# Two residual bottlenecks: local self-attention, then a Winograd 3x3 convolution

A Trainium2 kernel in Tile, and a series of changes to it. Each change is traced through the code, then its result is given.

The kernel runs 16 images of 1024 channels and 32x32 pixels through a bottleneck with 3x3 local self-attention, then through a bottleneck whose 3x3 convolution is done in Winograd form for four images at a time. The list `stages` fixes the order of the TensorE work, and the object `Side` slips Vector work (the weight transform, `attend` and `transform`) between those parts by two estimated clocks, `tensor` and `vector`. ScalarE evacuates PSUM with activations and writes each residual into PSUM as a seed, and DMAs through DRAM rooms change the layout between channel-major and head-major tiles. Every SBUF tile comes from a tagged pool with a fixed number of slots, and with all of them held a new tile waits until an older tile of its tag has seen its last access. Reads and writes of tiles are tracked, and the build places the semaphore waits between engines and DMAs from them.

## The inputs

The reference program's inputs, by name, type and shape:

~~~text
x: float32 [16, 1024, 32, 32]
L0_conv_w_conv1: float32 [256, 1024]
L0_conv_bn1_s: float32 [256]
L0_conv_bn1_b: float32 [256]
L0_conv_wq: float32 [256, 256]
L0_conv_bnq_s: float32 [256]
L0_conv_bnq_b: float32 [256]
L0_conv_wk: float32 [256, 256]
L0_conv_bnk_s: float32 [256]
L0_conv_bnk_b: float32 [256]
L0_conv_wv: float32 [256, 256]
L0_conv_bnv_s: float32 [256]
L0_conv_bnv_b: float32 [256]
L0_conv_pos_h: float32 [256, 3, 1]
L0_conv_pos_w: float32 [256, 1, 3]
L0_conv_bnatt_s: float32 [256]
L0_conv_bnatt_b: float32 [256]
L0_conv_w_conv3: float32 [1024, 256]
L0_conv_bn3_s: float32 [1024]
L0_conv_bn3_b: float32 [1024]
L1_conv_w1: float32 [256, 1024, 1, 1]
L1_conv_w2: float32 [256, 256, 3, 3]
L1_conv_w3: float32 [1024, 256, 1, 1]
L1_conv_g1: float32 [256]
L1_conv_b1: float32 [256]
L1_conv_m1: float32 [256]
L1_conv_v1: float32 [256]
L1_conv_g2: float32 [256]
L1_conv_b2: float32 [256]
L1_conv_m2: float32 [256]
L1_conv_v2: float32 [256]
L1_conv_g3: float32 [1024]
L1_conv_b3: float32 [1024]
L1_conv_m3: float32 [1024]
L1_conv_v3: float32 [1024]
~~~

## The kernel

This version passes the check below.

~~~python
from contextlib import ExitStack
import concourse.bass as bass
import concourse.tile as tile
from concourse import mybir
from concourse._compat import with_exitstack
from concourse.ap import AP
F32 = mybir.dt.float32
AF = mybir.ActivationFunctionType
ALU = mybir.AluOpType
AX = mybir.AxisListType
P = 128
B, C, H, W = 16, 1024, 32, 32
HW = H * W
WID = 256
NC = C // P
NW = WID // P
HALF = HW // 2
HROWS = H // 2
KK = 9
HEAD_DIM = 8
EPS = 1e-5
RELU = AF.Relu
CHUNKS = 8
NJ = 4
JROWS = H // NJ
JPIX = JROWS * W
PW = W + 2
HALO = (JROWS + 2) * PW
NPOS = 4
G = P // HEAD_DIM
NH = NW * G
NI = 6
NK = 4
TR = H // 4
TILES = TR * TR
_PARAMS = [
    ("L0_conv_bn1_s", NW), ("L0_conv_bn1_b", NW),
    ("L0_conv_bnq_s", NW), ("L0_conv_bnq_b", NW),
    ("L0_conv_bnk_s", NW), ("L0_conv_bnk_b", NW),
    ("L0_conv_bnv_s", NW), ("L0_conv_bnv_b", NW),
    ("L0_conv_bnatt_s", NW), ("L0_conv_bnatt_b", NW),
    ("L0_conv_bn3_s", NC), ("L0_conv_bn3_b", NC),
    ("L1_conv_g1", NW), ("L1_conv_g2", NW), ("L1_conv_g3", NC),
    ("L1_conv_b1", NW), ("L1_conv_b2", NW), ("L1_conv_b3", NC),
    ("L1_conv_m1", NW), ("L1_conv_m2", NW), ("L1_conv_m3", NC),
    ("L1_conv_v1", NW), ("L1_conv_v2", NW), ("L1_conv_v3", NC),
    ("L0_conv_pos_h", 3 * NW), ("L0_conv_pos_w", 3 * NW),
]
_COL = {}
_NPAR = 0
for _n, _k in _PARAMS:
    _COL[_n] = _NPAR
    _NPAR += _k
_NBN = NW + NW + NC
@with_exitstack
def sa_bottleneck_kernel(ctx: ExitStack, tc: tile.TileContext, x, w1t, wqkvt, w3t, u1t, u2t, u3t, params, out):
    nc = tc.nc
    ctx.enter_context(tc.manual_schedule())
    const = ctx.enter_context(tc.tile_pool(name="const", bufs=1))
    wpool = ctx.enter_context(tc.tile_pool(name="wpool", bufs=6))
    xpool = ctx.enter_context(tc.tile_pool(name="xpool", bufs=CHUNKS))
    hpool = ctx.enter_context(tc.tile_pool(name="hpool", bufs=5))
    apool = ctx.enter_context(tc.tile_pool(name="apool", bufs=1))
    ppool = ctx.enter_context(tc.tile_pool(name="ppool", bufs=2))
    zpool = ctx.enter_context(tc.tile_pool(name="zpool", bufs=3))
    psum = ctx.enter_context(tc.tile_pool(name="psum", bufs=4, space=bass.MemoryType.PSUM))
    dram = ctx.enter_context(tc.tile_pool(name="dram", bufs=1, space=bass.MemoryType.DRAM))
    par = const.tile([P, _NPAR], F32, tag="par", name="par")
    nc.scalar.dma_start(par, params)
    uw = dram.tile([NI, 3, P, NW, 2, WID], F32, tag="uw", name="uw")
    ws = dram.tile([2, 2, P, NW, C // 2], F32, tag="ws", name="ws")
    COLUMNS = (1, 3, 2, 4, 0, 5)
    ROWS = ((1, 2), (3, 4), (0, 5))
    queue, pieces, last_use = [], {}, {}
    def source(name, half):
        if name[0] == "U":
            return uw[int(name[1]), half]
        if name in ("w3", "u3"):
            return ws[name == "u3", half]
        if name[1] == "1":
            src = {"w1": w1t, "u1": u1t}[name].rearrange("(c p) n -> p c n", p=P)
            return src[:, half * NC // 2 : (half + 1) * NC // 2]
        at = {"wqk": slice(0, 2 * WID), "wv": slice(2 * WID, 3 * WID)}[name]
        return wqkvt.rearrange("(c p) n -> p c n", p=P)[:, :, at]
    def more_weights():
        if not queue:
            return
        key = name, of, half = queue.pop(0)
        t = wpool.tile([P, HW], F32, tag="w", name=f"{name}{half}_{of[0]}")
        src = source(name, half)
        n, k = src.shape[-1], 1
        for d in src.shape[1:-1]:
            k *= d
        view = t[:, : k * n].rearrange("p (c n) -> p c n", n=n)
        if len(src.shape) == 4:
            view = t.rearrange("p (m j o) -> p m j o", m=NW, j=2)
        if of[1] == 0 and name == "w1":
            for c in range(k):
                nc.sync.dma_start(view[:, c], src[:, c])
        else:
            nc.sync.dma_start(view, src)
        pieces[key] = view
    def done_with(key):
        if last_use[key] == now[0]:
            more_weights()
    now = [0]
    def col(name, j, n=1):
        return par[:, _COL[name] + j : _COL[name] + j + n]
    def bn_block(name):
        return par[:, _COL[name] : _COL[name] + _NBN]
    bn_inv = const.tile([P, _NBN], F32, tag="bn_inv", name="bn_inv")
    bn_sh = const.tile([P, _NBN], F32, tag="bn_sh", name="bn_sh")
    bn_a = const.tile([P, _NBN], F32, tag="bn_a", name="bn_a")
    bn_r = const.tile([P, _NBN], F32, tag="bn_r", name="bn_r")
    bn_t = const.tile([P, _NBN], F32, tag="bn_t", name="bn_t")
    nc.vector.tensor_scalar(bn_a, bn_block("L1_conv_v1"), EPS, None, ALU.add)
    nc.scalar.activation(bn_r, bn_a, AF.Sqrt)
    nc.vector.reciprocal(bn_t, bn_r)
    nc.vector.tensor_mul(bn_t, bn_t, bn_a)
    nc.vector.tensor_add(bn_t, bn_t, bn_r)
    nc.vector.tensor_scalar(bn_t, bn_t, 0.5, None, ALU.mult)
    nc.vector.reciprocal(bn_r, bn_t)
    nc.vector.tensor_mul(bn_inv, bn_r, bn_block("L1_conv_g1"))
    nc.vector.tensor_mul(bn_t, bn_inv, bn_block("L1_conv_m1"))
    nc.vector.tensor_sub(bn_sh, bn_block("L1_conv_b1"), bn_t)
    members = const.tile([P, G], F32, tag="members", name="members")
    nc.gpsimd.memset(members, 1.0)
    for base, sign in ((0, 1), (HEAD_DIM - 1, -1)):
        nc.gpsimd.affine_select(
            out=members,
            in_=members,
            compare_op=ALU.is_ge,
            fill=0.0,
            base=base,
            pattern=[[-sign * HEAD_DIM, G]],
            channel_multiplier=sign,
        )
    offsets = const.tile([P, NW, NPOS], F32, tag="offsets", name="offsets")
    pos = const.tile([P, NW, G, NPOS], F32, tag="pos", name="pos")
    for n in range(NW):
        for half, name in enumerate(("L0_conv_pos_h", "L0_conv_pos_w")):
            nc.vector.tensor_tensor(
                offsets[:, n, 2 * half : 2 * half + 2],
                col(name, 3 * n, 2),
                col(name, 3 * n + 2).to_broadcast([P, 2]),
                ALU.subtract,
            )
        nc.vector.tensor_tensor(
            pos[:, n],
            members.unsqueeze(2).to_broadcast([P, G, NPOS]),
            offsets[:, n].unsqueeze(1).to_broadcast([P, G, NPOS]),
            ALU.mult,
        )
    ones = const.tile([P, P], F32, tag="ones", name="ones")
    nc.gpsimd.memset(ones, 1.0)
    eye = const.tile([P, P], F32, tag="eye", name="eye")
    nc.gpsimd.affine_select(
        out=eye, in_=ones, compare_op=ALU.is_equal, fill=0.0, base=0, pattern=[[-1, P]], channel_multiplier=1
    )
    kp = const.tile([P, NW, H + 2, PW], F32, tag="kp", name="kp")
    nc.gpsimd.memset(kp, 0.0)
    vh = const.tile([P, NW * (H + 2), PW], F32, tag="vh", name="vh")
    scaled = {}
    def load_scaled():
        rooms = vh.rearrange("p r w -> p (r w)"), hpool.tile([P, 2 * HW], F32, tag="h", name="scaled")
        for which, src in enumerate((w3t, u3t)):
            for half in range(2):
                at = rooms[which][:, half * HW :][:, :HW].rearrange("p (n o) -> p n o", n=NW)
                nc.scalar.dma_start(at, src.rearrange("(n p) o -> p n o", p=P)[:, :, halves(half)])
                scaled[which, half] = at
    def clear_hidden():
        nc.gpsimd.memset(vh, 0.0)
    def scale_weights(which):
        scale = (col("L0_conv_bn3_s", 0, NC), bn_inv[:, 2 * NW : 2 * NW + NC])[which]
        row = psum.tile([P, C], F32, tag="ps", name="row")
        diag = zpool.tile([P, HW], F32, tag="z", name="diag")
        nc.vector.tensor_tensor(
            diag.rearrange("p (o m) -> p o m", m=P),
            eye.unsqueeze(1).to_broadcast([P, NC, P]),
            scale.unsqueeze(2).to_broadcast([P, NC, P]),
            ALU.mult,
        )
        for half in range(2):
            nc.tensor.matmul(row[:, halves(half)], ones, diag[:, halves(half)], start=True, stop=True)
        for half in range(2):
            t = scaled[which, half]
            nc.vector.tensor_tensor(
                t, t, row[:, halves(half)].unsqueeze(1).to_broadcast([P, NW, HALF]), ALU.mult
            )
            nc.sync.dma_start(ws[which, half], t)
    taps = []
    def load_taps():
        n = 3 * WID
        for m, (tag, shape) in enumerate((("e", [P, KK, JPIX]), ("bnv", [P, HEAD_DIM, HALO]))):
            t = apool.tile(shape, F32, tag=tag, name="g").rearrange("p a b -> p (a b)")
            g = [t[:, i * n : (i + 1) * n] for i in range(3)]
            for i in range(3):
                nc.scalar.dma_start(g[i], u2t[m * P : (m + 1) * P, i * n : (i + 1) * n])
            taps.append(g)
    def winograd_weights():
        n = 3 * WID
        first, second = (ppool.tile([P, 4 * HW], F32, tag="t", name="g") for _ in range(2))
        one, two, three = first[:, : 2 * HW], first[:, 2 * HW :], second[:, : 2 * HW]
        def sums(dst, a, s, t0, t1):
            nc.scalar.activation(t0, a[1], AF.Identity, scale=-1 / 6)
            nc.scalar.activation(t1, a[1], AF.Identity, scale=1 / 12)
            nc.vector.tensor_add(s, a[0], a[2])
            for to, op in zip(dst[1:3], (ALU.add, ALU.subtract)):
                nc.vector.scalar_tensor_tensor(to, s, -1 / 6, t0, ALU.mult, op)
            nc.vector.scalar_tensor_tensor(s, a[0], 0.25, a[2], ALU.mult, ALU.add)
            for to, op in zip(dst[3:5], (ALU.add, ALU.subtract)):
                nc.vector.scalar_tensor_tensor(to, s, 1 / 6, t1, ALU.mult, op)
            nc.scalar.activation(dst[0], a[0], AF.Identity, scale=0.25)
            if dst[5] is not None:
                nc.scalar.activation(dst[5], a[2], AF.Identity)
        def along(m, i, row):
            t = hpool.tile([P, 2 * HW], F32, tag="h", name="u")[:, : NI * WID]
            u = t.rearrange("p (j o) -> p j o", j=NI)
            small = three[:, 2 * n :].rearrange("p (j o) -> p j o", o=WID)
            sums(
                [u[:, COLUMNS.index(j)] for j in range(NI)],
                [row[:, j * WID : (j + 1) * WID] for j in range(3)],
                small[:, 0], small[:, 1], one[:, 2 * n : 2 * n + WID],
            )
            nc.sync.dma_start(uw[i, :, :, m].rearrange("k p j o -> p k (j o)"), t.rearrange("p (k n) -> p k n", k=3))
        for m, g in enumerate(taps):
            rows_ = [one[:, :n], one[:, n : 2 * n], two[:, :n], two[:, n : 2 * n], three[:, :n]]
            s, t = three[:, n : 2 * n], second[:, 2 * HW :]
            sums(rows_ + [None], g, s, t[:, :n], t[:, n : 2 * n])
            yield 6.0
            for i, row in enumerate(rows_ + [g[2]]):
                along(m, i, row)
                yield 3.0
    def inside(t, n):
        return t[:, n, 1 : 1 + H, 1 : 1 + W]
    def rows(ap):
        return ap.rearrange("p (r w) -> p r w", w=W)
    def halves(half):
        return slice(half * HALF, (half + 1) * HALF)
    loads, loaded, stored, credits, freed = [], {}, {}, [CHUNKS], []
    def more_loads():
        while credits[0] and loads:
            kind, b, c = loads[0]
            if kind == "V":
                if forms.get(b, 0) < NK:
                    return
                src = form_room(b)[c].rearrange("p k n -> p (k n)")
            elif kind == "r":
                if (b, c) not in stored:
                    return
                src = stored[b, c]
            else:
                src = x[b, c * P : (c + 1) * P, :]
            t = xpool.tile([P, HW], F32, tag="x", name=f"{kind}_{b}_{c}".translate(str.maketrans(" ,", "__", "()")))
            (nc.scalar if kind == "x" and b == 0 else nc.gpsimd).dma_start(t, src)
            loaded[loads.pop(0)] = t
            credits[0] -= 1
    def free(late):
        if late:
            freed.append(1)
            credits[0] += len(freed) - 1
            del freed[1:]
        else:
            credits[0] += 1 + len(freed)
            freed.clear()
        more_loads()
    def piece(name, half):
        return name, owner[now[0], name, half], half
    def reduce_part(c, ps, src, name):
        key = piece(name, c * 2 // NC)
        wt = pieces[key]
        for n in range(NW):
            for half in range(2):
                nc.tensor.matmul(
                    ps[n][:, halves(half)],
                    wt[:, c % (NC // 2), n * P : (n + 1) * P],
                    src[:, halves(half)],
                    start=(c == 0),
                    stop=(c == NC - 1),
                )
        if c % (NC // 2) == NC // 2 - 1:
            done_with(key)
    def two_sums():
        return [psum.tile([P, HW], F32, tag="ps", name="ps") for _ in range(NW)]
    class Expand:
        def __init__(self, name, b, kind, shift):
            self.name, self.b, self.kind, self.shift = name, b, kind, shift
            self.ahead, self.tiles = {}, {}
        def seed(self, o):
            ps = psum.tile([P, HW], F32, tag="ps", name="ps")
            t = self.tiles[o] = loaded.pop((self.kind, self.b, o))
            nc.scalar.activation(ps, t, AF.Identity)
            self.ahead[o] = ps
        def products(self, o):
            key = piece(self.name, o * 2 // NC)
            for half in range(2):
                for n in range(NW):
                    nc.tensor.matmul(
                        self.ahead[o][:, halves(half)],
                        pieces[key][:, n, o % (NC // 2) * P :][:, :P],
                        self.src[:, n, halves(half)],
                        start=False,
                        stop=(n == NW - 1),
                        skip_group_check=True,
                    )
            if o % (NC // 2) == NC // 2 - 1:
                done_with(key)
        def result(self, o, to):
            t = self.tiles.pop(o)
            nc.scalar.activation(t, self.ahead.pop(o), RELU, bias=self.shift(o), scale=1.0)
            nc.scalar.dma_start(to, t)
            return t
    sums = {}
    def expand(name, b):
        if (name, b) not in sums:
            sums[name, b] = (
                Expand(name, b, "s", lambda o: col("L0_conv_bn3_b", o))
                if name == "w3"
                else Expand(name, b, "r", lambda o: bn_sh[:, 2 * NW + o : 2 * NW + o + 1])
            )
        return sums[name, b]
    hidden, projected, attended = {}, {}, {}
    CHUNK, RELAY, EXP, LATE = 3.43, 13.0, 3.0, 30.0
    def by_quarter(name, b, width, per):
        t = dram.tile([NJ, NW, P * per // HEAD_DIM, width], F32, tag=f"{name}{b}", name=name)
        return t.rearrange("j n c w -> n c j w"), t.rearrange("j n (g d) w -> (j n g) (d w)", d=per)
    def project(b):
        h = hidden.pop(b)
        def conv(which, n):
            ps = psum.tile([P, HW], F32, tag="ps", name="ps")
            name, at = ("wqk", which * WID) if which < 2 else ("wv", 0)
            key, at = piece(name, 0), at + n * P
            for half in range(2):
                for m in range(NW):
                    nc.tensor.matmul(
                        ps[:, halves(half)],
                        pieces[key][:, m, at : at + P],
                        h[:, m, halves(half)],
                        start=(m == 0),
                        stop=(m == NW - 1),
                    )
            if n == NW - 1 and which:
                done_with(key)
            return ps
        def norm(dst, src, name, n, func):
            nc.scalar.activation(
                dst, src, func,
                bias=col(f"L0_conv_{name}_b", n), scale=col(f"L0_conv_{name}_s", n),
            )
        def halo(name, which, func):
            room, backs[name] = by_quarter(name, b, HALO, HEAD_DIM)
            for n in range(NW):
                norm(inside(kp, n), rows(conv(which, n)), name, n, func)
                block = kp[:, n]
                nc.sync.dma_start(
                    room[n], AP(block.tensor, block.offset, [block.ap[0], [JROWS * PW, NJ], [1, HALO]])
                )
                yield CHUNK
        backs = relaid[b] = {}
        q = hpool.tile([P, NW, HW], F32, tag="h", name=f"q_{b}")
        room, backs["q"] = by_quarter("q", b, JPIX, HEAD_DIM)
        for n in range(NW):
            norm(q[:, n, :], conv(0, n), "bnq", n, RELU)
            nc.sync.dma_start(room[n], q[:, n, :].rearrange("p (j w) -> p j w", j=NJ))
            yield CHUNK
        def positions():
            ps = psum.tile([P, HW], F32, tag="ps", name="ps")
            for half in range(2):
                for n in range(NW):
                    nc.tensor.matmul(
                        ps[n * G * NPOS : (n + 1) * G * NPOS, halves(half)],
                        pos[:, n].rearrange("p g t -> p (g t)"),
                        q[:, n, halves(half)],
                        start=True,
                        stop=True,
                    )
            by_offset = q[:, 0, :]
            nc.scalar.activation(by_offset, ps, AF.Identity)
            room, backs["pos"] = by_quarter("pos", b, JPIX, NPOS)
            by_offset = by_offset.rearrange("p (j w) -> p j w", j=NJ)
            for n in range(NW):
                nc.sync.dma_start(room[n], by_offset[n * G * NPOS : (n + 1) * G * NPOS])
        for n, cost in enumerate(halo("bnk", 1, RELU)):
            if n == 0:
                yield cost
                positions()
                yield 1.9
            else:
                side.add(b)
                written.add(("qk", b))
                relay("qk", b)
                yield cost
        for n, cost in enumerate(halo("bnv", 2, AF.Identity)):
            if n:
                written.add(("v", b))
                relay("v", b)
            yield cost
    relaid, written, room_for, come = {}, set(), {("qk", 0), ("v", 0)}, {}
    def relay(what, b):
        if not ((what, b) in written and (what, b) in room_for):
            return
        come[what, b] = max(side.vector, side.tensor) if b else side.tensor
        moved, backs = projected.setdefault(b, {}), relaid[b]
        if what == "qk":
            shapes = (("q", "qc", [HEAD_DIM, JPIX]), ("bnk", "bnk", [HEAD_DIM, HALO]), ("pos", "pc", [NPOS, JPIX]))
        else:
            shapes = (("bnv", "bnv", [HEAD_DIM, HALO]),)
        for name, tag, shape in shapes:
            t = apool.tile([P] + shape, F32, tag=tag, name=f"{tag}_{b}")
            nc.gpsimd.dma_start(t.rearrange("p d w -> p (d w)"), backs[name])
            moved[name] = t.rearrange("p d (r w) -> p d r w", w=PW) if shape[1] == HALO else t
    def make_room(what, b):
        room_for.add((what, b))
        relay(what, b)
    def by_row(t):
        return t.rearrange("p d (r w) -> p d r w", w=W)
    def logits(b):
        qc, kc = (projected[b][name] for name in ("q", "bnk"))
        e = apool.tile([P, KK, JPIX], F32, tag="e", name=f"e_{b}")
        t = ppool.tile([P, 2, HEAD_DIM, JPIX], F32, tag="t", name="prod")
        for k in range(0, KK, 2):
            of = min(2, KK - k)
            for two in range(of):
                i, j = divmod(k + two, 3)
                nc.vector.tensor_tensor(
                    by_row(t[:, two]), by_row(qc), kc[:, :, i : i + JROWS, j : j + W], ALU.mult
                )
            yield 2.3 * of
            u = t[:, :of]
            nc.vector.tensor_add(u[:, :, 0:4], u[:, :, 0:4], u[:, :, 4:8])
            nc.vector.tensor_add(u[:, :, 0:2], u[:, :, 0:2], u[:, :, 2:4])
            nc.vector.tensor_add(e[:, k : k + of, :], u[:, :, 0], u[:, :, 1])
            yield 2.3 * of
        pc = projected[b]["pos"]
        by_tap = e.rearrange("p (i j) n -> p i j n", i=3)
        shape = [P, 2, 3, JPIX]
        part = by_tap[:, 0:2]
        nc.vector.tensor_tensor(part, part, pc[:, 0:2].unsqueeze(2).to_broadcast(shape), ALU.add)
        shape = [P, 3, 2, JPIX]
        part = by_tap[:, :, 0:2]
        nc.vector.tensor_tensor(part, part, pc[:, 2:4].unsqueeze(1).to_broadcast(shape), ALU.add)
        yield 3.5
        mx = apool.tile([P, JPIX], F32, tag="mx", name="mx")
        nc.vector.tensor_reduce(mx, e.rearrange("p k n -> p n k"), AX.X, ALU.max)
        yield 2.7
        nc.vector.tensor_tensor(e, e, mx.unsqueeze(1).to_broadcast([P, KK, JPIX]), ALU.subtract)
        yield 2.6
        yield lambda: nc.scalar.activation(e, e, AF.Exp)
        make_room("qk", b + 1)
        se = apool.tile([P, JPIX], F32, tag="mx", name="se")
        t = zpool.tile([P, 4, JPIX], F32, tag="z", name="tree")
        nc.vector.tensor_add(t, e[:, 0:4, :], e[:, 4:8, :])
        nc.vector.tensor_add(t[:, 0:2, :], t[:, 0:2, :], t[:, 2:4, :])
        nc.vector.tensor_add(se, t[:, 0, :], t[:, 1, :])
        nc.vector.tensor_add(se, se, e[:, 8, :])
        nc.vector.reciprocal(se, se)
        yield 3.9
        weights_of[b] = e, se
    weights_of = {}
    def weighted(b):
        e, se = weights_of.pop(b)
        vc = projected.pop(b)["bnv"]
        both = ppool.tile([P, 2, HEAD_DIM, JPIX], F32, tag="t", name="acc")
        acc, t = both[:, 0], both[:, 1]
        def term(k, dst):
            i, j = divmod(k, 3)
            nc.vector.tensor_tensor(
                by_row(dst),
                rows(e[:, k, :]).unsqueeze(1).to_broadcast([P, HEAD_DIM, JROWS, W]),
                vc[:, :, i : i + JROWS, j : j + W],
                ALU.mult,
            )
        term(0, acc)
        yield 2.3
        for k in range(1, KK):
            term(k, t)
            nc.vector.tensor_add(acc, acc, t)
            yield 4.6
        nc.vector.tensor_mul(acc, acc, se.unsqueeze(1).to_broadcast([P, HEAD_DIM, JPIX]))
        summed[b], back = by_quarter("a", b, JPIX, HEAD_DIM)
        nc.sync.dma_start(back, acc.rearrange("p d w -> p (d w)"))
        make_room("v", b + 1)
        side.ready[b] = side.vector + 2.3 + RELAY
        fetch_attended()
        yield 2.3
    summed, next_fused = {}, [0]
    def fetch_attended():
        b = next_fused[0]
        if b in summed and b not in attended and b not in relu_done:
            a = attended[b] = hpool.tile([P, NW, HW], F32, tag="h", name=f"a_{b}")
            for n in range(NW):
                nc.sync.dma_start(a[:, n, :].rearrange("p (j w) -> p j w", j=NJ), summed[b][n])
            side.ready[b] = max(side.ready[b], side.tensor + 8.0)
    def finish_attended(b):
        if b in relu_done:
            return
        relu_done.add(b)
        for n in range(NW):
            nc.scalar.activation(
                attended[b][:, n, :], attended[b][:, n, :], RELU,
                bias=col("L0_conv_bnatt_b", n), scale=col("L0_conv_bnatt_s", n),
            )
    relu_done = set()
    def attend(b):
        yield from logits(b)
        yield "v"
        yield from weighted(b)
    forms, form_rooms = {}, {}
    def form_room(b):
        b -= b % NK
        if b not in form_rooms:
            t = dram.tile([NI, 3, P, NK, TILES * NW * 2], F32, tag=f"v{b}", name="v")
            form_rooms[b] = {(i, two): t[i, two] for i in range(NI) for two in range(3)}
        return form_rooms[b]
    def transform(b):
        lines = NW * (H + 2)
        def scaled_sum(to, a, by, b):
            nc.vector.scalar_tensor_tensor(to, a, by, b, ALU.mult, ALU.add)
        def first_two(to, d):
            scaled_sum(to[0], d[2], -4.0, d[4])
            scaled_sum(to[1], d[1], -4.0, d[3])
            nc.vector.tensor_tensor(to[0], to[0], to[1], ALU.add)
            scaled_sum(to[1], to[1], -2.0, to[0])
        def next_two(to, d):
            nc.vector.tensor_tensor(to[0], d[4], d[2], ALU.subtract)
            nc.vector.tensor_tensor(to[1], d[3], d[1], ALU.subtract)
            scaled_sum(to[0], to[1], 2.0, to[0])
            scaled_sum(to[1], to[1], -4.0, to[0])
        def outer_two(to, d):
            for i in range(2):
                scaled_sum(to[i], d[i + 2], -5.0, d[i + 4])
                scaled_sum(to[i], d[i], 4.0, to[i])
        pairs = ((first_two, (1, 2)), (next_two, (3, 4)), (outer_two, (0, 5)))
        t = ppool.tile([P, 4 * HW], F32, tag="t", name="form")[:, : NI * TR * lines]
        t = t.rearrange("p (j c l) -> p j c l", j=NI, c=TR)
        cols = [AP(vh.tensor, vh.offset + j, [vh.ap[0], [PW, lines], [4, TR]]) for j in range(NI)]
        for make, two in pairs:
            at = [COLUMNS.index(j) for j in two]
            make([t[:, a].rearrange("p c l -> p l c") for a in at], cols)
            yield 2.9
        room = form_room(b)
        t = t.rearrange("p j c (m r) -> p (j c m) r", m=NW)
        for make, two in pairs:
            v = [zpool.tile([P, HW], F32, tag="z", name="v")[:, : NI * TILES * NW] for _ in two]
            make(
                [u.rearrange("p (l r) -> p l r", r=TR) for u in v],
                [t[:, :, i : i + 4 * TR - 3 : 4] for i in range(NI)],
            )
            for i, u in zip(two, v):
                u = u.rearrange("p (k n) -> p k n", k=3)
                whole = form_rooms[b - b % NK][i, 0]
                nc.sync.dma_start(
                    AP(
                        whole.tensor, whole[:, b % NK].offset,
                        [[NK * TILES * NW * 2, P], [P * NK * TILES * NW * 2, 3], [1, TILES * NW * 2]],
                    ),
                    u,
                )
            yield 4.5
        forms[b - b % NK] = forms.get(b - b % NK, 0) + 1
        more_loads()
    def winograd_conv(b):
        ys = [hpool.tile([P, NW, HW], F32, tag="h", name=f"y_{b + k}") for k in range(NK)]
        for k in range(NK):
            hidden_one[b + k] = ys[k]
        place = [
            [y.rearrange("p n (r four w) -> p four (n r) w", four=4, w=W)[:, r] for r in range(4)] for y in ys
        ]
        acc, ones, twos, z = {}, {}, {}, {}
        room = ppool.tile([P, 4 * HW], F32, tag="t", name="z")
        def products(i, two):
            if i not in acc:
                acc[i] = psum.tile([P, 2, NK, NW, TILES], F32, tag="ps", name="ps")
            key = piece(f"U{i}", two)
            v = loaded.pop(("V", b, (i, two))).rearrange("p (k j c m r) -> p j m k r c", k=NK, j=2, c=TR, m=NW)
            for at in range(2):
                start = two == 0 or (two == 2 and at == 1)
                for n in range(NW):
                    for m in range(NW):
                        nc.tensor.matmul(
                            acc[i][:, at, :, n, :],
                            pieces[key][:, m, at, n * P : (n + 1) * P],
                            v[:, at, m],
                            start=(start and m == 0 and n == 0),
                            stop=(m == NW - 1),
                            skip_group_check=True,
                        )
            done_with(key)
            free(False)
        def pair(t):
            return t.rearrange("p (a n) -> p a n", a=2)
        def bank(i, at):
            return acc[i][:, at].rearrange("p k n t -> p (k n t)")
        def copied(i, of, by):
            t = of[i] = zpool.tile([P, HW], F32, tag="z", name="z")
            nc.scalar.activation(t, acc[i].rearrange("p a k n t -> p (a k n t)"), AF.Identity, scale=by)
        def scaled_sum(to, a, by, b):
            nc.vector.scalar_tensor_tensor(to, a, by, b, ALU.mult, ALU.add)
        def along(i):
            nc.vector.tensor_tensor(ones[i], ones[i], twos[i], ALU.subtract)
            z[i] = room[:, (i + 1) % 2 * 2 * HW :][:, : 2 * HW]
            to = z[i].rearrange("p (n c) -> p c n", c=4)
            d, s = pair(ones[i]), pair(twos[i])
            scaled_sum(to[:, 1], d[:, 1], 2.0, d[:, 0])
            scaled_sum(to[:, 3], d[:, 1], 8.0, d[:, 0])
            scaled_sum(to[:, 2], s[:, 1], 4.0, s[:, 0])
            return 3.4
        def last(i):
            to = z[i].rearrange("p (n c) -> p c n", c=4)
            nc.vector.tensor_tensor(to[:, 0], pair(twos[i])[:, 1], bank(i, 0), ALU.add)
            nc.vector.tensor_tensor(to[:, 3], to[:, 3], bank(i, 1), ALU.add)
            def of_image(i, k):
                return z[i][:, k * NW * HW // 4 :][:, : NW * HW // 4].rearrange("p (l w) -> p l w", w=W)
            if i in (1, 3):
                return 1.4
            if i == 2:
                for k in range(NK):
                    nc.vector.tensor_tensor(place[k][0], of_image(1, k), of_image(2, k), ALU.add)
                    nc.vector.tensor_tensor(place[k][1], of_image(1, k), of_image(2, k), ALU.subtract)
                return 7.0
            if i == 4:
                nc.vector.tensor_tensor(z[3], z[3], z[4], ALU.add)
                scaled_sum(z[4], z[4], -2.0, z[3])
                for k in range(NK):
                    for r, j, four in ((0, 3, 4.0), (1, 4, 8.0)):
                        scaled_sum(place[k][r + 2], of_image(j, k), four, place[k][r])
                        scaled_sum(place[k][r], of_image(j, k), float(r + 1), place[k][r])
                return 17.0
            r = 0 if i == 0 else 3
            for k in range(NK):
                nc.vector.tensor_tensor(place[k][r], of_image(i, k), place[k][r], ALU.add)
            return 4.2
        for one, two in ROWS:
            for part in range(3):
                for i in (one, two):
                    products(i, part)
                    if part == 0:
                        copied(i, ones, 2.0)
                    elif part == 1:
                        copied(i, twos, 1.0)
                        side.other(along(i))
                    else:
                        side.other(last(i))
                    yield CHUNK
    hidden_one = {}
    def finish_winograd(b):
        y = hidden_one[b]
        for n in range(NW):
            nc.scalar.activation(
                y[:, n, :], y[:, n, :], RELU,
                bias=bn_sh[:, NW + n : NW + n + 1], scale=bn_inv[:, NW + n : NW + n + 1],
            )
    class Side:
        def __init__(self):
            self.tensor, self.vector = 30.0, 20.0
            self.jobs, self.firsts, self.exp, self.ready = [], [], None, {}
        def add(self, b):
            self.jobs.append({"b": b, "parts": attend(b), "needs": "qk", "at": 0.0})
        def first(self, parts, at, late):
            self.firsts.append({"parts": parts, "at": at, "late": late})
        def begins(self):
            other, at = None, 1e6
            if self.jobs:
                other = self.jobs[0]
                what = other["needs"], other["b"]
                at = max(self.vector, other["at"], come[what] + RELAY if what in come else 1e6)
                if self.exp:
                    at = max(at, self.exp[0] + EXP)
            if self.firsts:
                job = self.firsts[0]
                if job.get("begun") or self.vector > job["late"] or max(self.vector, job["at"]) < at:
                    return job, max(self.vector, job["at"])
            return other, at
        def step(self):
            job, self.vector = self.begins()
            if self.exp and ("needs" in job or self.exp[0] < self.tensor):
                self.fire()
            cost = next(job["parts"], "end")
            if cost == "end":
                (self.jobs if "needs" in job else self.firsts).remove(job)
            elif "needs" not in job:
                job["begun"] = True
                self.vector += cost
            elif cost == "v":
                job["needs"] = cost
            elif callable(cost):
                self.exp = self.vector, cost
                if job["b"] == 0:
                    self.fire()
            else:
                self.vector += cost
        def fire(self):
            at, exp = self.exp
            exp()
            self.exp = None
            self.jobs[0]["at"] = max(at, self.tensor) + EXP
        def run(self):
            while True:
                if self.exp and self.exp[0] < self.tensor:
                    self.fire()
                if self.begins()[1] >= self.tensor:
                    return
                self.step()
        def passes(self, us, leave=True):
            self.tensor += us
            if leave:
                self.run()
        def other(self, us):
            self.vector = max(self.vector, self.tensor) + us
        def finish(self, b):
            while any(job["b"] == b for job in self.jobs):
                if self.exp and not self.firsts:
                    self.tensor = max(self.tensor, self.exp[0])
                    self.fire()
                self.step()
        def finish_firsts(self):
            while self.firsts:
                self.step()
        def until(self, us):
            self.tensor = max(self.tensor, us)
            self.run()
    side = Side()
    stages = []
    for text in (
        "P0 P1 P2 P3 F0 P4 F1 P5 P6 F2 P7 F3 C8 Q8 W0 V8 U0 U1 U2 U3",
        "F4 P9 F5 P10 F6 F7 C11 Q11 W4 V11 U4 U5 U6 U7",
        "F8 P12 F9 P13 F10 F11 C14 Q14 W8 V14 U8 U9 U10:0123",
        "F12 P15 F13 F14 F15 U10:4567 U11:012345 W12 U11:67 U12 U13 U14 U15",
    ):
        for word in text.split():
            b, _, of = word[1:].partition(":")
            for letter in "CQV" if word[0] == "P" else word[0]:
                kind = {"C": "conv1", "Q": "qk", "V": "v", "F": "fused", "W": "wino", "U": "u3"}[letter]
                stages.append((kind, int(b), [int(o) for o in of] or range(NC)))
    def weights_of_stage(kind, b, of):
        if kind == "conv1":
            return [("w1", half) for half in range(2)]
        if kind == "qk":
            return [("wqk", 0)]
        if kind == "v":
            return [("wv", 0)]
        if kind == "fused":
            return [("w3", 0), ("u1", 0), ("w3", 1), ("u1", 1)]
        if kind == "wino":
            return [(f"U{i}", part) for two in ROWS for part in range(3) for i in two]
        if kind == "u3":
            return [("u3", half) for half in sorted({o * 2 // NC for o in of})]
        return []
    owner, near = {}, {}
    for at, (kind, b, of) in enumerate(stages):
        for name, half in weights_of_stage(kind, b, of):
            before, whose = near.get((name, half), (-9, b))
            if at - before > 3 or name in ("w3", "u1"):
                whose = (b, at)
                queue.append((name, whose, half))
            owner[at, name, half] = whose
            near[name, half] = at, whose
            last_use[name, whose, half] = at
        if kind == "wino":
            loads += [("V", b, (i, part)) for two in ROWS for part in range(3) for i in two]
        else:
            loads += [
                (what, b, c)
                for c in of
                for what in {"conv1": ["x"], "fused": ["s"], "u3": ["r"]}.get(kind, [])
            ]
    projections = {}
    def first_conv(b):
        ps = two_sums()
        for c in range(NC):
            reduce_part(c, ps, loaded.pop(("x", b, c)), "w1")
            free(False)
            if c == NC - 1:
                h = hidden[b] = hpool.tile([P, NW, HW], F32, tag="h", name=f"h_{b}")
                for n in range(NW):
                    nc.scalar.activation(
                        h[:, n, :], ps[n], RELU, bias=col("L0_conv_bn1_b", n), scale=col("L0_conv_bn1_s", n)
                    )
            yield CHUNK
    def hidden_rows(n):
        return vh[:, n * (H + 2) + 1 :][:, :H, 1 : 1 + W]
    def fused(b, then):
        side.finish(b)
        fetch_attended()
        side.until(side.ready[b])
        finish_attended(b)
        conv3 = expand("w3", b)
        conv3.src = attended.pop(b)
        following = [(conv3, o) for o in range(2, NC)] + then
        done, ps = {}, None
        for o in range(NC + 1):
            if o < NC:
                conv3.products(o)
                room = stored[b, o] = dram.tile([P, HW], F32, tag=f"r{b}_{o}", name="r")
                done[o] = conv3.result(o, room)
                if o < len(following):
                    into, which = following[o]
                    into.seed(which)
                yield CHUNK
            if o:
                ps = ps or two_sums()
                reduce_part(o - 1, ps, done.pop(o - 1), "u1")
                free(True)
                if o == NC:
                    side.finish_firsts()
                    for n in range(NW):
                        nc.scalar.activation(
                            hidden_rows(n), rows(ps[n]), RELU,
                            bias=bn_sh[:, n : n + 1], scale=bn_inv[:, n : n + 1],
                        )
                    side.first(transform(b), side.tensor + CHUNK + 6.0, side.tensor + (0.0 if b % NK == NK - 1 else LATE))
                yield CHUNK
    def last_sum(b, of, then):
        last = expand("u3", b)
        last.src = hidden_one[b]
        following = [(last, o) for o in of[2:]] + then
        for at, o in enumerate(of):
            last.products(o)
            if at < len(following):
                into, which = following[at]
                into.seed(which)
            last.result(o, out[b, o * P : (o + 1) * P, :])
            free(True)
            yield CHUNK
    def seeds(at):
        if at < len(stages):
            kind, b, of = stages[at]
            if kind in ("fused", "u3"):
                return [(expand("w3" if kind == "fused" else "u3", b), o) for o in of[:2]]
        return []
    hooks = {}
    def run(at):
        now[0] = at
        kind, b, of = stages[at]
        then = seeds(at + 1)
        for after in stages[at : at + 3]:
            if after[0] == "fused":
                next_fused[0] = after[1]
                break
        fetch_attended()
        if kind == "fused":
            parts, count = fused(b, then), 2 * NC
        elif kind == "u3":
            parts, count = last_sum(b, of, then), len(of)
        elif kind == "conv1":
            parts, count = first_conv(b), NC
        elif kind == "qk":
            parts, count = projections.setdefault(b, project(b)), 5
        elif kind == "v":
            parts, count = projections[b], 2
        else:
            side.finish_firsts()
            parts, count = winograd_conv(b), 18
        alone = kind not in ("fused", "u3")
        for part in range(count):
            if alone and then and part >= count - 2 and kind != "wino":
                into, which = then[part - count + 2]
                if which not in into.ahead and which not in into.tiles:
                    into.seed(which)
            if made:
                finish_winograd(made.pop(0))
            cost = next(parts)
            if part == 0 and kind == "fused" and stages[at + 1][0] == "fused":
                next_fused[0] = stages[at + 1][1]
            fetch_attended()
            side.passes(cost, leave=kind != "wino" or part < 3)
            if kind != "wino":
                for c in list(attended):
                    if side.ready[c] + 8 < side.tensor:
                        finish_attended(c)
            if (kind, b, part) in hooks:
                hooks[kind, b, part]()
        if kind == "wino":
            following = then or seeds(at + 2)
            following[0][0].seed(following[0][1])
            finish_winograd(b)
            made.extend(range(b + 1, b + NK))
            if then:
                following[1][0].seed(following[1][1])
                finish_winograd(made.pop(0))
    made = []
    def at_first():
        more_loads()
        load_taps()
        load_scaled()
        for _ in range(4):
            more_weights()
        side.first(winograd_weights(), 24.0, 0.0)
        hooks["v", 0, 0] = lambda: scale_weights(0)
        hooks["v", 0, 1] = lambda: scale_weights(1)
        hooks["conv1", 2, 0] = clear_hidden
    at_first()
    for at in range(len(stages)):
        run(at)
def kernel(**inputs):
    import numpy as _np
    import concourse.bacc as _bacc
    import concourse.tile as _tile
    from concourse import mybir as _mybir
    from concourse.bass_utils import run_bass_kernel_spmd as _run
    a = {name: _np.asarray(v) for name, v in inputs.items()}
    def columns(v):
        v = v.reshape(-1, P, v.size // v.shape[0])
        return v.transpose(1, 0, 2).reshape(P, -1)
    layout = {
        "x": a["x"].reshape(B, C, HW),
        "w1t": a["L0_conv_w_conv1"].T,
        "wqkvt": _np.concatenate([a[f"L0_conv_w{n}"].T for n in "qkv"], axis=1),
        "w3t": a["L0_conv_w_conv3"].T,
        "u1t": a["L1_conv_w1"].reshape(WID, C).T,
        "u2t": a["L1_conv_w2"].transpose(1, 2, 3, 0).reshape(WID, KK * WID),
        "u3t": a["L1_conv_w3"].reshape(C, WID).T,
        "params": _np.concatenate([columns(a[name]) for name, _ in _PARAMS], axis=1),
    }
    nc = _bacc.Bacc("TRN2", target_bir_lowering=False, num_devices=1)
    arrays, args = {}, []
    for name, v in layout.items():
        v = _np.ascontiguousarray(v)
        arrays[f"in_{name}_dram"] = v
        args.append(
            nc.dram_tensor(f"in_{name}_dram", v.shape, _mybir.dt.from_np(v.dtype), kind="ExternalInput").ap()
        )
    args.append(nc.dram_tensor("out_0_dram", (B, C, HW), _mybir.dt.float32, kind="ExternalOutput").ap())
    with _tile.TileContext(nc) as tc:
        sa_bottleneck_kernel(tc, *args)
    r = _run(nc, [arrays], core_ids=[0])
    return r.results[0]["out_0_dram"].reshape(B, C, H, W)
~~~

## The check

Each version is built for the chip and then run in the instruction-level simulator with its race detector on. The run must end, and the outputs must be finite and agree with the reference within bounds. A version can fail by a data race (a PSUM bank conflict among them), a semaphore race, a deadlock, NaN or inf, wrong values, a read of memory that it has not written, or a refusal by the build. The simulator fills memory that was never written with NaN and refuses most reads of bytes that still belong to an earlier tile. Tile gives a tile its slot at its first write; tiles of one tag take their slots in the order in which the code first writes them, while other ready work may be reordered; a deadlock over slots is found when the kernel is built.

## Change 1, to the kernel above

~~~diff
--- before.py
+++ after.py
@@ -61,7 +61,7 @@
     xpool = ctx.enter_context(tc.tile_pool(name="xpool", bufs=CHUNKS))
     hpool = ctx.enter_context(tc.tile_pool(name="hpool", bufs=5))
     apool = ctx.enter_context(tc.tile_pool(name="apool", bufs=1))
-    ppool = ctx.enter_context(tc.tile_pool(name="ppool", bufs=2))
+    ppool = ctx.enter_context(tc.tile_pool(name="ppool", bufs=4))
     zpool = ctx.enter_context(tc.tile_pool(name="zpool", bufs=3))
     psum = ctx.enter_context(tc.tile_pool(name="psum", bufs=4, space=bass.MemoryType.PSUM))
     dram = ctx.enter_context(tc.tile_pool(name="dram", bufs=1, space=bass.MemoryType.DRAM))
@@ -173,7 +173,7 @@
     def scale_weights(which):
         scale = (col("L0_conv_bn3_s", 0, NC), bn_inv[:, 2 * NW : 2 * NW + NC])[which]
         row = psum.tile([P, C], F32, tag="ps", name="row")
-        diag = zpool.tile([P, HW], F32, tag="z", name="diag")
+        diag = ppool.tile([P, 2 * HW], F32, tag="t", name="diag")[:, :C]
         nc.vector.tensor_tensor(
             diag.rearrange("p (o m) -> p o m", m=P),
             eye.unsqueeze(1).to_broadcast([P, NC, P]),
~~~

The change raises `ppool` from two buffers to four and allocates `diag` in `scale_weights` from `ppool` under tag `"t"`, sliced to `C` columns, instead of from `zpool`. Two things are to be checked: whether each `diag` obtains a `"t"` slot while `winograd_weights` holds `first` and `second`, and whether all SBUF pools together fit in a partition with four `ppool` slots of `4 * HW` floats.

`winograd_weights` draws `first` and `second` from tag `"t"`, and each `scale_weights` call, hooked to `("v", 0, 0)` and `("v", 0, 1)`, draws one `diag`. These are the first four tiles of the tag, so four slots serve them without a wait. Only the two `nc.tensor.matmul` calls of its own `scale_weights` read a `diag`, and `[:, :C]` gives the 8 x 128 columns that its `rearrange` needs. That place holds.

The bytes per partition decide. `wpool` takes 6 x 4,096 = 24,576, `xpool` 32,768 and `hpool` 5 x 8,192 = 40,960. The six tags of `apool` take 9,216 + 10,880 + 10,880 + 8,192 + 4,096 + 1,024 = 44,288. In `const`, `kp` and `vh` take 9,248 each, and `ones`, `eye`, `pos` and `par` 1,920 more. Together that is 163,008.

The Trainium skill's SBUF page leaves about 208 KiB, or 212,992 bytes, usable. Less than 49,984 remains for `ppool`, and four slots of `4 * HW` floats need 65,536. The build cannot place `ppool`.

Verdict: the build refuses it.

Result: the version was refused by the build.

~~~text
ValueError: Not enough space for pool "ppool" with 64 kb per partition, max_allocated=0 in MemoryType.SB. There was 48.25 kb per partition left
  Pool allocated at kernel.py:64
  line 925, in kernel: sa_bottleneck_kernel(tc, *args)
~~~

## Change 2, to the kernel above

~~~diff
--- before.py
+++ after.py
@@ -199,8 +199,7 @@
             taps.append(g)
     def winograd_weights():
         n = 3 * WID
-        first, second = (ppool.tile([P, 4 * HW], F32, tag="t", name="g") for _ in range(2))
-        one, two, three = first[:, : 2 * HW], first[:, 2 * HW :], second[:, : 2 * HW]
+        one, two, three = (ppool.tile([P, 2 * HW], F32, tag="t", name="g") for _ in range(3))
         def sums(dst, a, s, t0, t1):
             nc.scalar.activation(t0, a[1], AF.Identity, scale=-1 / 6)
             nc.scalar.activation(t1, a[1], AF.Identity, scale=1 / 12)
@@ -225,7 +224,8 @@
             nc.sync.dma_start(uw[i, :, :, m].rearrange("k p j o -> p k (j o)"), t.rearrange("p (k n) -> p k n", k=3))
         for m, g in enumerate(taps):
             rows_ = [one[:, :n], one[:, n : 2 * n], two[:, :n], two[:, n : 2 * n], three[:, :n]]
-            s, t = three[:, n : 2 * n], second[:, 2 * HW :]
+            s = three[:, n : 2 * n]
+            t = hpool.tile([P, 2 * HW], F32, tag="h", name="t")
             sums(rows_ + [None], g, s, t[:, :n], t[:, n : 2 * n])
             yield 6.0
             for i, row in enumerate(rows_ + [g[2]]):
~~~

The change makes `one`, `two` and `three` separate `ppool` tiles rather than halves of `first` and `second`, and takes the scratch `t` from `hpool` once per tap group. Two things are to be checked: whether the two `"t"` slots of `ppool` can serve `one`, `two` and `three` over their lifetimes, and whether `t` obtains an `"h"` slot among `scaled`, `h_0`, `q_0` and the `u` tiles.

Tag `"t"` has `bufs=2`, and a tile claims its slot at its first write. In the first `sums(rows_ + [None], ...)` the two opening activations write only `t`. Then `nc.vector.tensor_add(s, a[0], a[2])` writes `three`, because `s = three[:, n : 2 * n]`: one slot. The loop over `dst[1:3]` writes `one[:, n : 2 * n]`: two slots. Its second trip writes `two[:, :n]`, which needs a third.

That instruction, `nc.vector.scalar_tensor_tensor(to, s, -1 / 6, t0, ALU.mult, op)`, itself reads `s`, so `three` stays held until it has run. `one` stays held too: every `along` call uses `one[:, 2 * n : 2 * n + WID]` as scratch, and the third call reads `two[:, :n]`. So `two` waits for `one` or `three`, and both wait for work that needs `two`. The circle is closed.

In `hpool`, `scaled`, `h_0` and `q_0` leave two of five slots. `t` is last read inside its own `sums`, and each `u` by its store, so tag `"h"` turns over. The deadlock lies in tag `"t"` alone.

Verdict: it deadlocks.

Result: the version deadlocked.

~~~text
DeadlockException: Deadlock detected!
Tile g_173 (needed by I-180, InstTensorScalarPtr from kernel.py::208) is waiting for a slot of tag 't' of pool 'ppool' (bufs=2); all of that tag's slots are held by g_172, g_174.
If the tiles on a line above must be live at the same time, raise bufs= for their tag or give some of them another tag.
  line 924, in kernel: with _tile.TileContext(nc) as tc:
~~~

## Change 3, to the kernel above

~~~diff
--- before.py
+++ after.py
@@ -359,10 +359,6 @@
         backs = relaid[b] = {}
         q = hpool.tile([P, NW, HW], F32, tag="h", name=f"q_{b}")
         room, backs["q"] = by_quarter("q", b, JPIX, HEAD_DIM)
-        for n in range(NW):
-            norm(q[:, n, :], conv(0, n), "bnq", n, RELU)
-            nc.sync.dma_start(room[n], q[:, n, :].rearrange("p (j w) -> p j w", j=NJ))
-            yield CHUNK
         def positions():
             ps = psum.tile([P, HW], F32, tag="ps", name="ps")
             for half in range(2):
@@ -380,16 +376,18 @@
             by_offset = by_offset.rearrange("p (j w) -> p j w", j=NJ)
             for n in range(NW):
                 nc.sync.dma_start(room[n], by_offset[n * G * NPOS : (n + 1) * G * NPOS])
-        for n, cost in enumerate(halo("bnk", 1, RELU)):
-            if n == 0:
-                yield cost
-                positions()
-                yield 1.9
-            else:
-                side.add(b)
-                written.add(("qk", b))
-                relay("qk", b)
-                yield cost
+        k = halo("bnk", 1, RELU)
+        yield next(k)
+        for n in range(NW):
+            norm(q[:, n, :], conv(0, n), "bnq", n, RELU)
+            nc.sync.dma_start(room[n], q[:, n, :].rearrange("p (j w) -> p j w", j=NJ))
+            yield CHUNK
+        yield next(k)
+        positions()
+        side.add(b)
+        written.add(("qk", b))
+        relay("qk", b)
+        yield 2.5
         for n, cost in enumerate(halo("bnv", 2, AF.Identity)):
             if n:
                 written.add(("v", b))
@@ -440,8 +438,14 @@
         part = by_tap[:, :, 0:2]
         nc.vector.tensor_tensor(part, part, pc[:, 2:4].unsqueeze(1).to_broadcast(shape), ALU.add)
         yield 3.5
+        def tree(op, to):
+            t = zpool.tile([P, 4, JPIX], F32, tag="z", name="tree")
+            nc.vector.tensor_tensor(t, e[:, 0:4, :], e[:, 4:8, :], op)
+            nc.vector.tensor_tensor(t[:, 0:2, :], t[:, 0:2, :], t[:, 2:4, :], op)
+            nc.vector.tensor_tensor(to, t[:, 0, :], t[:, 1, :], op)
+            nc.vector.tensor_tensor(to, to, e[:, 8, :], op)
         mx = apool.tile([P, JPIX], F32, tag="mx", name="mx")
-        nc.vector.tensor_reduce(mx, e.rearrange("p k n -> p n k"), AX.X, ALU.max)
+        tree(ALU.max, mx)
         yield 2.7
         nc.vector.tensor_tensor(e, e, mx.unsqueeze(1).to_broadcast([P, KK, JPIX]), ALU.subtract)
         yield 2.6
~~~

The change computes the first `bnk` block before `q`, moves `positions()` after the second, and replaces the softmax maximum's `tensor_reduce` with a pairwise `tree`. Two things are to be checked: whether `relay("qk", b)` still follows all writes of the `q`, `bnk` and `pos` rooms within five resumptions of `project`, and whether `zpool` has a slot for each added `tree` tile beside the Winograd `"z"` tiles.

The first `next(k)` writes and stores `bnk` block 0. The second and third resumptions store `q` for n = 0 and 1, and the fourth, again `next(k)`, stores `bnk` block 1. The fifth runs `positions()`, which stores both `pos` parts, then `relay("qk", b)`, and yields 2.5. That makes five yields for `count` 5. The stores and the relay's `nc.gpsimd.dma_start` access the same DRAM tiles, so the loads wait for the stores to complete. `done_with` on `wqk` still falls on block 1, its last use.

`tree` claims one `"z"` tile of 4,096 bytes, and its third Vector instruction is the last reader. No `yield` lies inside, and the sum's tile comes later. `zpool` has three slots. `transform` holds two `v` tiles, whose stores are issued before `yield 4.5`. In a Winograd stage side work runs only for `part < 3`. After part 0 `ones[1]` is held, after part 1 also `ones[2]`. After part 2 `along(1)` has been issued, so `ones[2]` and `twos[1]` remain. One slot is left for `tree` each time.

Verdict: it passes the check.

Result: the version passed the check.

## Change 4, on top of change 3

~~~diff
--- before.py
+++ after.py
@@ -672,8 +672,9 @@
                     at = max(at, self.exp[0] + EXP)
             if self.firsts:
                 job = self.firsts[0]
-                if job.get("begun") or self.vector > job["late"] or max(self.vector, job["at"]) < at:
-                    return job, max(self.vector, job["at"])
+                ready = max(self.vector, job["at"])
+                if ready < at or (ready == at and (job.get("begun") or self.vector > job["late"])):
+                    return job, ready
             return other, at
         def step(self):
             job, self.vector = self.begins()
@@ -684,7 +685,9 @@
                 (self.jobs if "needs" in job else self.firsts).remove(job)
             elif "needs" not in job:
                 job["begun"] = True
+                cost, rest = cost if isinstance(cost, tuple) else (cost, 0.0)
                 self.vector += cost
+                job["at"] = self.vector + rest
             elif cost == "v":
                 job["needs"] = cost
             elif callable(cost):
@@ -700,9 +703,9 @@
             self.jobs[0]["at"] = max(at, self.tensor) + EXP
         def run(self):
             while True:
-                if self.exp and self.exp[0] < self.tensor:
+                if self.exp and self.exp[0] < self.tensor + 4.0:
                     self.fire()
-                if self.begins()[1] >= self.tensor:
+                if self.begins()[1] >= self.tensor + 4.0:
                     return
                 self.step()
         def passes(self, us, leave=True):
~~~

The change selects between `firsts` and `jobs` by earliest ready time, lets a first job yield a delay, and extends `run` 4.0 beyond `side.tensor`. Two things are to be checked: whether two `"t"` slots suffice wherever `attend` can interleave with `winograd_weights` or `transform`, and whether `finish_firsts` still issues every `transform` read of `vh` before `fused` overwrites it.

After each step of a first job, `job["at"] = self.vector + rest`. `winograd_weights` yields 6.0 and 3.0, `transform` 2.9 and 4.5: plain floats, so `rest` is 0.0 and `ready` equals `self.vector`. The rival's `at` is never below `self.vector`, so a begun first job wins by `ready < at` or, on a tie, by `job.get("begun")`. It reaches its end with no `attend` step in between.

`winograd_weights` begins in the first `passes`, when `jobs` is empty, so both its `"t"` tiles are finished with before `attend(0)` starts. Later, of `self.jobs`, only `self.jobs[0]` is stepped. It holds one `"t"` tile, `prod` up to the last tap and then `acc`. With the one `form` tile of `transform` that makes two, and `ppool` has two.

`finish_firsts` loops on `while self.firsts`. A step may advance an `attend`, but those are finite, and a job not yet relayed carries 1e6. `transform` leaves the list only at `"end"`, after the three `make` calls that read `vh` through `cols`. The activations into `hidden_rows(n)` are written after that loop, so they wait for those reads.

Verdict: it passes the check.

Result: the version passed the check.

## Change 5, to the kernel above

~~~diff
--- before.py
+++ after.py
@@ -652,7 +652,7 @@
             )
     class Side:
         def __init__(self):
-            self.tensor, self.vector = 30.0, 20.0
+            self.tensor = self.vector = 20.0
             self.jobs, self.firsts, self.exp, self.ready = [], [], None, {}
         def add(self, b):
             self.jobs.append({"b": b, "parts": attend(b), "needs": "qk", "at": 0.0})
@@ -808,7 +808,7 @@
                             hidden_rows(n), rows(ps[n]), RELU,
                             bias=bn_sh[:, n : n + 1], scale=bn_inv[:, n : n + 1],
                         )
-                    side.first(transform(b), side.tensor + CHUNK + 6.0, side.tensor + (0.0 if b % NK == NK - 1 else LATE))
+                    side.first(transform(b), side.tensor + CHUNK + 6.0, side.tensor + LATE)
                 yield CHUNK
     def last_sum(b, of, then):
         last = expand("u3", b)
@@ -863,7 +863,7 @@
             if part == 0 and kind == "fused" and stages[at + 1][0] == "fused":
                 next_fused[0] = stages[at + 1][1]
             fetch_attended()
-            side.passes(cost, leave=kind != "wino" or part < 3)
+            side.passes(cost, leave=kind != "wino")
             if kind != "wino":
                 for c in list(attended):
                     if side.ready[c] + 8 < side.tensor:
~~~

The change starts `side.tensor` at 20.0, gives every `transform` the `LATE` allowance, and runs no side work in `passes` during Winograd stages. Two things are to be checked: whether `transform(b)` for each group's last image completes before `winograd_conv` pops its `"V"` tiles, and whether `winograd_weights` issues its last read of `taps` before `relay("v", 0)` claims the `"bnv"` slot.

`fused` appends `transform(b)` after `side.finish_firsts()` has drained the previous one. For a group's last image, `run` calls `side.finish_firsts()` before `winograd_conv(b)`. The job leaves `firsts` only at its end, after raising `forms` to 4 and calling `more_loads()`. The test `forms.get(b, 0) < NK` then lets the `"V"` loads go ahead of the pops, and each `free(False)` admits the next. `LATE` and `leave` do not touch that drain.

`side.tensor` starts at 20.0. Eight parts of 3.43 give 47.44, `qk` adds 15.62, and the first `v` part gives 66.49, where `relay("v", 0)` is called. The weight job starts at 24.0, and its last six `along` steps begin at 54, 57, 60, 63, 66 and 69. The sixth reads `g[2]` of `taps[1]`, the `"bnv"` tile, so it is written after the relay, in the `passes` to 69.92.

The slot frees only after that read, so the `nc.gpsimd` DMA waits. `along` uses `nc.scalar`, `nc.vector` and `nc.sync`, with `u` in an `"h"` slot that earlier stores release. Nothing behind the DMA is needed, and the taps stay intact.

Verdict: it passes the check.

Result: the version passed the check.

## Change 6, on top of change 5

~~~diff
--- before.py
+++ after.py
@@ -566,8 +566,7 @@
         place = [
             [y.rearrange("p n (r four w) -> p four (n r) w", four=4, w=W)[:, r] for r in range(4)] for y in ys
         ]
-        acc, ones, twos, z = {}, {}, {}, {}
-        room = ppool.tile([P, 4 * HW], F32, tag="t", name="z")
+        acc, ones, twos, z, rooms = {}, {}, {}, {}, []
         def products(i, two):
             if i not in acc:
                 acc[i] = psum.tile([P, 2, NK, NW, TILES], F32, tag="ps", name="ps")
@@ -598,7 +597,9 @@
             nc.vector.scalar_tensor_tensor(to, a, by, b, ALU.mult, ALU.add)
         def along(i):
             nc.vector.tensor_tensor(ones[i], ones[i], twos[i], ALU.subtract)
-            z[i] = room[:, (i + 1) % 2 * 2 * HW :][:, : 2 * HW]
+            if i % 2 == (i > 0):
+                rooms.append(ppool.tile([P, 4 * HW], F32, tag="t", name="z"))
+            z[i] = rooms[-1][:, (i % 2 == (i == 0)) * 2 * HW :][:, : 2 * HW]
             to = z[i].rearrange("p (n c) -> p c n", c=4)
             d, s = pair(ones[i]), pair(twos[i])
             scaled_sum(to[:, 1], d[:, 1], 2.0, d[:, 0])
~~~

The change replaces the single `room` tile in `winograd_conv` with `ppool` tiles that `along` allocates into `rooms` as rows are reached. Two things are to be checked: whether the parity tests give `z[i]` regions that stay intact until `last` reads them, and whether the `"t"` slots cover all `rooms` tiles live together plus any tile of an `attend` paused when the stage begins.

`i % 2 == (i > 0)` is true for 1, 3, 0 and 5, so these rows each get a new tile at offset 0. Rows 2 and 4 take the upper half, at `2 * HW`, of the tiles of 1 and 3. No two live `z[i]` share bytes, so each region is intact when `last` reads it.

For `(0, 5)`, `along(0)` writes one tile that `last(0)` still reads, and `along(5)` writes another before `last(0)` is issued. That is two slots of tag `"t"`. Ahead of stage W0, `side.vector` passes the `late` bound of `transform(3)` when `logits(5)` has done the trips k = 0, 2 and 4. `transform(3)` then keeps its turn to the end, and `leave=kind != "wino"` runs no step during the stage. `logits(5)` stays paused, holding `prod`.

So `prod` and row 0's tile fill both slots, and the first `scaled_sum` of `along(5)` waits. `last(0)` and the trips k = 6 and 8, which would free them, are Vector instructions written later. The kernel asks for `tc.manual_schedule()`, and the Trainium skill's PSUM page calls this queue strict FIFO, so they stay behind the waiting `scaled_sum`. Neither slot is ever freed.

Verdict: it deadlocks.

Result: the version deadlocked.

~~~text
DeadlockException: Deadlock detected!
Tile z_2688 (needed by I-2689, InstTensorScalarPtr from kernel.py::597) is waiting for a slot of tag 't' of pool 'ppool' (bufs=2); all of that tag's slots are held by prod_2258, z_2669.
Tile r_1_0_2775 (needed by I-2776, InstDMACopy from kernel.py::255) is waiting for a slot of tag 'x' of pool 'xpool' (bufs=8); all of that tag's slots are held by r_0_0_2588, r_0_1_2602, r_0_2_2635, r_0_3_2650, r_0_4_2664, r_0_5_2683, r_0_6_2702, r_0_7_2720.
If the tiles on a line above must be live at the same time, raise bufs= for their tag or give some of them another tag.
  line 925, in kernel: with _tile.TileContext(nc) as tc:
~~~
